# A change to a kernel

A Trainium2 kernel in raw Bass. Each change is traced through the code before it is run; then its result is given, and at the end why.

## The inputs

The reference program's inputs, by name, type and shape:

~~~text
x: float32 [16, 64, 512]
ctx_4096: float32 [16, 128, 512]
L0_xattn_Wq: float32 [512, 4096]
L0_xattn_Wk: float32 [512, 512]
L0_xattn_Wv: float32 [512, 512]
L0_xattn_Wo: float32 [4096, 512]
L0_attn_wq: float32 [512, 512]
L0_attn_wk: float32 [512, 512]
L0_attn_wv: float32 [512, 512]
L0_attn_wo: float32 [512, 512]
L0_ffn_router_weight: float32 [64, 512]
L0_ffn_router_bias: float32 [64]
L0_ffn_expert_bias: float32 [64, 512]
~~~

## The kernel

This version passes the check below. Parts that the changes do not touch are left out, as marked.

~~~python
from contextlib import ExitStack
import concourse.bass as bass
from concourse import mybir
import numpy as np
F32 = mybir.dt.float32
F32R = mybir.dt.float32r
ALU = mybir.AluOpType
ACT = mybir.ActivationFunctionType
AX = mybir.AxisListType
P = 128
D = 512
KT = D // P
B, NL, NC = 16, 64, 128
NK = NL + NC
TT = B * NL // P
# ... lines 16 to 18 left out
E = 64
# ... lines 20 to 22 left out
def wait_pos(eng, sem, value):
    if isinstance(value, int) and value <= 0:
        return
    eng.wait_ge(sem, value)
def wait_apart(eng, sem, value):
    if not isinstance(value, int):
# ... lines 29 to 35 left out
def load_wq(sp, env, c, i):
    wait_pos(sp, env["wq_low"], c - 1)
    row = (c // (2 * G)) * G + c % G
    sp.dma_start(env["wq_f"][:, i], env["wq"][bass.ds(row, 1)].rearrange("r p (k d) -> p (r k) d", k=KT))\
# ... lines 40 to 44 left out
def low_wq(dve, env, c, i):
    dve.wait_ge(env["wq_high"], c + 1)
    dve.tensor_tensor(env["wq_split"][1][:, i], env["wq_f"][:, i], env["wq_split"][0][:, i].bitcast(F32),
                      ALU.subtract).then_inc(env["wq_low"], 1)
def next_stage_views(env):
    xnT, q_all, wq_f, wq_split = env["xnT"], env["q_all"], env["wq_f"], env["wq_split"]
    env["c_w_f"] = [q_all[:, 0, i * KT:(i + 1) * KT, :] for i in range(2)]
    env["c_w"] = {name: [xnT[n][:, :, i * D:(i + 1) * D] for i in range(2)] for n, name in enumerate("kq")}
    env["c_rows"] = [q_all[:, 1, i, :] for i in range(G)]
    env["c_xn"], env["d_xn"] = (wq_f[:, i].rearrange("p k n -> p (k n)") for i in range(2))
    env["c_xT"], env["d_xT"] = ([w[:, i] for w in wq_split] for i in range(2))
# ... lines 56 to 61 left out
def c_low_slice(dve, env, n, k):
    high, low = (w[:, k, :] for w in env["c_w"]["kq"[n]])
    dve.wait_ge(env["c_w_high"], KT * n + k + 1)
    dve.tensor_tensor(low, env["c_w_f"][n][:, k, :], high.bitcast(F32), ALU.subtract).then_inc(env["c_w_low"], 1)
def c_weights_split(n):
    return KT * min(n + 1, 2) + max(n - 1, 0)
def c_tile(env, t):
    return env["x1"][:, bass.ds(t, 1), :].rearrange("p t d -> p (t d)")
# ... lines 70 to 74 left out
def c_inverse_deviation(pool, env, t):
    wait_apart(pool, env["c_stats_ready"], 2 * t + 2)
    pool.tensor_scalar(env["c_var"][:], env["c_mv"][:, 1:2], EPS, None, ALU.add).then_inc(env["c_var_ready"], 1)
# ... lines 78 to 80 left out
def c_normalised(dve, env, t):
    dve.wait_ge(env["c_rstd_ready"], t + 1)
    wait_pos(dve, env["c_xT_ps"], t)
    dve.tensor_scalar(env["c_xn"], c_tile(env, t), env["c_mv"][:, 0:1], env["c_rstd"][:], ALU.subtract, ALU.mult)\
        .then_inc(env["c_xn_ready"], 1)
def c_x_turned(pe, env, t, bank):
    pe.wait_ge(env["c_xn_ready"], t + 1)
    for k in range(KT):
        last = pe.transpose(bank[:, k * P:(k + 1) * P], env["c_xn"][:, k * P:(k + 1) * P], env["ident"][:])
    last.then_inc(env["c_xT_ps"], 1)
def c_high_x(act, env, t, bank):
    act.wait_ge(env["c_xT_ps"], t + 1)
    wait_pos(act, env["vp_ps"], t)
    act.activation(env["c_xT"][0].rearrange("p k n -> p (k n)"), bank[:], ACT.Copy).then_inc(env["c_xT_high"], 1)
def c_low_x(dve, env, t, bank):
    high, low = (a.rearrange("p k n -> p (k n)") for a in env["c_xT"])
    dve.wait_ge(env["c_xT_high"], t + 1)
    dve.tensor_tensor(low, bank[:], high.bitcast(F32), ALU.subtract).then_inc(env["c_xT_low"], 1)
def stage_keys_values(nc, env):
    ctx = ExitStack()
    with ctx:
        def sb(name, shape, dt=F32):
            return ctx.enter_context(nc.sbuf_tensor(name, shape, dt))
        def ps(name):
            return ctx.enter_context(nc.psum_tensor(name, [P, 512], F32))
        def sem(name):
            return ctx.enter_context(nc.semaphore(name))
        x1, xnT, ident = env["x1"], env["xnT"], env["ident"]
        wk_f = sb("wk_f", [P, KT, D])
        wv_f = sb("wv_f", [P, KT, D])
        wk = [sb(f"wk_{n}", [P, KT, D], F32R) for n in "hl"]
        wv = [sb(f"wv_{n}", [P, KT, D], F32R) for n in "hl"]
        ctx_f = [sb(f"ctx_f{i}", [P, KT, 2, NC]) for i in range(2)]
        seq = [[sb(f"seq{i}_{n}", [P, KT, 2 * NK], F32R) for n in "hl"] for i in range(2)]
# ... lines 115 to 119 left out
        xn = sb("a_xn", [P, 2, D])
# ... lines 121 to 125 left out
        ps_t = ps("a_ps_t")
        ps_k = [ps(f"a_ps_k{i}") for i in range(2)]
        ps_v = [ps(f"a_ps_v{i}") for i in range(3)]
# ... lines 129 to 151 left out
        def _(sp):
            def load(t, i):
                wait_pos(sp, xn_ready, t - 1)
                sp.dma_start(x1[:, bass.ds(t, 1), :], env["x"][bass.ds(t, 1)].rearrange("t p d -> p t d"))\
                    .then_inc(x_in[i], 16)
                wait_pos(sp, ctx_low, t - 1)
                sp.dma_start(ctx_f[i][:], env["ctxT"][bass.ds(t, 1)].rearrange("t p c -> p (t c)")
                             .rearrange("p (k b n) -> p k b n", k=KT, b=2)).then_inc(ctx_in[i], 16)
            def store(t, i):
                wait_apart(sp, k_out, HK * (t + 1))
                sp.wait_ge(v_out, 3 * (t + 1))
                sp.dma_start(env["kv_dram"][bass.ds(t, 1)].rearrange("t p c -> p (t c)"),
# ... lines 164 to 179 left out
        def _(pool):
            pool.memset(ident[:], 0.0).then_inc(ident_ready, 1)
            pool.wait_ge(ident_ready, 1)
            pool.affine_select(out=ident[:], in_=ident[:], compare_op=ALU.not_equal, fill=1.0, base=0,
                               pattern=[[-1, P]], channel_multiplier=1).then_inc(ident_ready, 1)
            pool.memset(minus_half[:], -0.5).then_inc(ident_ready, 1)
            def inverse_deviation(t, i):
                wait_apart(pool, ln_steps, 2 * t + 2)
                pool.tensor_scalar(var[:, i, :], mv[:, i, 1:2], EPS, None, ALU.add).then_inc(var_ready, 1)
                pool.wait_ge(var_ready, t + 1)
                pool.tensor_tensor(rstd[:, i, :], var[:, i, :], minus_half[:], ALU.pow).then_inc(rstd_ready, 1)
            def keep_latents(t, i):
                pool.wait_ge(lat_low, t + 1)
                for n in range(2):
                    last = pool.tensor_copy(xnT[n][:, :, bass.ds(t * P, P)], latents(seq[i][n]).bitcast(F32))
# ... lines 195 to 205 left out
        def _(act):
# ... lines 207 to 211 left out
            def split_latents(tb, i):
# ... lines 213 to 215 left out
                act.activation(latents(seq[i][0]), ps_t[:].rearrange("p (k n) -> p k n", k=KT),
# ... lines 217 to 225 left out
            for n, (f, _, _) in enumerate(weight_parts):
# ... lines 227 to 246 left out
        def _(dve):
            def layernorm(tb, i):
# ... lines 249 to 251 left out
                xt = x1[:, bass.ds(t, 1), :].rearrange("p t d -> p (t d)")
# ... lines 253 to 256 left out
                dve.tensor_scalar(xn[:, i, :], xt, mv[:, i, 0:1], rstd[:, i, :], ALU.subtract, ALU.mult)\
                    .then_inc(xn_ready, 1)
            def split_ctx(tb, i):
                t = 2 * tb + i
                dve.wait_ge(ctx_high, t + 1)
                dve.tensor_tensor(contexts(seq[i][1]), ctx_f[i][:], contexts(seq[i][0]).bitcast(F32),
                                  ALU.subtract).then_inc(ctx_low, 1)
            def split_latents(tb, i):
                t = 2 * tb + i
                dve.wait_ge(lat_high, t + 1)
                dve.tensor_tensor(latents(seq[i][1]), ps_t[:].rearrange("p (k n) -> p k n", k=KT),
                                  latents(seq[i][0]).bitcast(F32), ALU.subtract).then_inc(lat_low, 1)
# ... lines 269 to 276 left out
            for n, (f, _, _) in enumerate(weight_parts):
                high, low = split_parts[n]
                dve.wait_ge(w_high, n + 1)
                dve.tensor_tensor(low, f, high.bitcast(F32), ALU.subtract).then_inc(w_low, 1)
# ... lines 281 to 298 left out
        def _(pe):
            def transposes(t, i):
                pe.wait_ge(xn_ready, t + 1)
                wait_pos(pe, lat_low, t)
                for k in range(KT):
                    last = pe.transpose(ps_t[:, k * P:(k + 1) * P], xn[:, i, k * P:(k + 1) * P], ident[:])
# ... lines 305 to 349 left out
def stage_cross_attention(nc, env):
    ctx = ExitStack()
    with ctx:
        def sb(name, shape, dt=F32):
            return ctx.enter_context(nc.sbuf_tensor(name, shape, dt))
        def ps(name):
            return ctx.enter_context(nc.psum_tensor(name, [P, 512], F32))
        def sem(name):
            return ctx.enter_context(nc.semaphore(name))
# ... lines 359 to 364 left out
        x1, xnT, ident = env["x1"], env["xnT"], env["ident"]
        wq = env["wq_split"]
        wo_f = sb("wo_f", [P, 2, D])
        wo = [sb(f"wo_{n}", [P, WO_RING, D], F32R) for n in "hl"]
        kv_f = sb("kv_f", [P, 2, KV])
        kv = [sb(f"kv_{n}", [P, 2, KV], F32R) for n in "hl"]
        q_all = env["q_all"]
        q = [sb(f"q_{n}", [P, 2, G, NL], F32R) for n in "hl"]
        probs = [sb(f"probs{i}", [P, NL + 4 * NK]) for i in range(2)]
        pT_ctx = [sb(f"pT_ctx_{n}", [P, 512], F32R) for n in "hl"]
        pT_lat = [sb(f"pT_lat_{n}", [P, 512], F32R) for n in "hl"]
        oT = [sb(f"oT_{n}", [P, 2, G, P], F32R) for n in "hl"]
# ... lines 377 to 379 left out
        ps_q = [ps(f"ps_q{i}") for i in range(2)]
        ps_s = [ps(f"ps_s{i}") for i in range(2)]
        ps_tc, ps_tl, ps_o, ps_y = ps("ps_tc"), ps("ps_tl"), ps("ps_o"), ps("ps_y")
# ... lines 383 to 403 left out
        def _(sp):
            def load_kv(pair, i):
                wait_pos(sp, kv_low, pair - 1)
                t, h = pair % TT, pair // TT
                sp.dma_start(kv_f[:, i, :], env["kv_dram"][bass.ds(t, 1), :, bass.ds(h * KV, KV)]
# ... lines 409 to 428 left out
        def _(pool):
            def load_wo(w, i):
                wait_pos(pool, wo_low, w - 1)
                pool.dma_start(wo_f[:, i, :], env["wo"][bass.ds(w * HD, HD), :]).then_inc(wo_in[i], 16)
            def split_wo(w, i):
# ... lines 434 to 436 left out
                place = bass.ds(w % WO_RING, 1)
                pool.tensor_copy(wo[0][:, place, :], wo_f[:, i:i + 1, :]).then_inc(wo_high, 1)
                wait_apart(pool, wo_high, w + 1)
                pool.tensor_tensor(wo[1][:, place, :], wo_f[:, i:i + 1, :], wo[0][:, place, :].bitcast(F32),
                                   ALU.subtract).then_inc(wo_low, 1)
# ... lines 442 to 453 left out
        def step_queries(bi, k):
            return q_all[:, bass.ds((bi // 2) % 2, 1), :, bass.ds((bi % 2) * 4 * NL + k * NL, NL)]\
# ... lines 456 to 460 left out
        def tail_slice(bi, k):
            return 4 * bi + k - (STEPS - 2 * KT + 1) if isinstance(bi, int) else -1
        @block.scalar
        def _(act):
            def queries_out(c, i, parity, g):
                act.wait_ge(q_ps, c + 1)
                act.activation(q_all[:, bass.ds(parity, 1), bass.ds(g, 1), :].rearrange("p a g t -> p (a g t)"),
# ... lines 468 to 536 left out
        def _(dve):
            def low_kv(pair, i):
                dve.wait_ge(kv_high, pair + 1)
                dve.tensor_tensor(kv[1][:, i, :], kv_f[:, i, :], kv[0][:, i, :].bitcast(F32), ALU.subtract)\
                    .then_inc(kv_low, 1)
            def low_q(bi, k):
                dve.wait_ge(q_high, 4 * bi + k + 1)
                dve.tensor_tensor(q[1][:, k % 2], step_queries(bi, k), q[0][:, k % 2].bitcast(F32), ALU.subtract)\
# ... lines 545 to 552 left out
            def normalise(bi, k):
# ... lines 554 to 557 left out
                for j in range(4):
                    p = probs[i][:, NL + j * NK:NL + (j + 1) * NK]
                    last = dve.tensor_scalar(p, p, rsum[:, i, j:j + 1], None, ALU.mult)
                last.then_inc(probs_ready, 1)
            def low_probs(bi, k):
                n, rows = 4 * bi + k, slice(k % 2 * NL, k % 2 * NL + NL)
                dve.wait_ge(pT_high, 2 * n + 1)
                dve.tensor_tensor(pT_ctx[1][:], ps_tc[:], pT_ctx[0][:].bitcast(F32), ALU.subtract).then_inc(pT_low, 1)
                dve.wait_ge(pT_high, 2 * n + 2)
                dve.tensor_tensor(pT_lat[1][rows, :], ps_tl[rows, :], pT_lat[0][rows, :].bitcast(F32), ALU.subtract)\
                    .then_inc(pT_low, 1)
            def add_output(pair):
                dve.wait_ge(y_head, (pair + 1) * G)
                xt = x1[:, bass.ds(pair % TT, 1), :].rearrange("p t d -> p (t d)")
                dve.tensor_tensor(xt, ps_y[:], xt, ALU.add).then_inc(x_added, 1)
            def low_out(bi, k):
                dve.wait_ge(oT_high, 4 * bi + k + 1)
                cols = slice(k % 2 * NL, (k % 2 + 1) * NL)
                dve.tensor_tensor(oT[1][:, k // 2, :, cols], ps_o[:].rearrange("p (g t) -> p g t", g=G),
                                  oT[0][:, k // 2, :, cols].bitcast(F32), ALU.subtract).then_inc(oT_low, 1)
            def body(bi, wqs=4, first=False, last=False):
                for k in range(4):
                    row_max(bi, k)
                    if k % 2 and not first:
                        add_output(2 * bi + k // 2 - 2)
# ... lines 583 to 613 left out
            add_output(STEPS // 2 - 2)
            c_low_x(dve, env, 0, ps_q[0])
            c_low_slice(dve, env, 1, KT - 1)
            add_output(STEPS // 2 - 1)
        @block.tensor
        def _(pe):
# ... lines 620 to 623 left out
            def queries(c, i, half):
                pe.wait_ge(wq_low, c + 1)
                wait_pos(pe, q_out, c - 1)
                product(ps_q[i][:], [(wq[a][:, i, t, :], xnT[b][:, t, bass.ds(half * HT, HT)])
# ... lines 628 to 642 left out
            def transposes(bi, k):
# ... lines 644 to 646 left out
                for j in range(4):
                    start = NL + j * NK + (NL if s else 0)
                    last = pe.transpose(ps_tc[:, j * P:(j + 1) * P], probs[s][:, start:start + NC], ident[:])
                last.then_inc(pT_ps, 1)
                for j in range(4):
                    if s:
                        last = pe.transpose(ps_tl[:, j * P:(j + 1) * P], probs[s][:, j * NK:j * NK + P], ident[:])
                    else:
                        start = NL + j * NK + NC
                        last = pe.transpose(ps_tl[0:NL, j * P:(j + 1) * P], probs[s][:, start:start + NL], ident[:])
                last.then_inc(pT_ps, 1)
            def output_product(pair, i, heads):
                if 0 in heads:
                    pe.wait_ge(oT_low, 2 * (pair + 1))
                    wait_pos(pe, x_added, pair)
                for g in heads:
                    w = pair // TT * G + g
                    pe.wait_ge(wo_low, w + 1)
                    for n, (a, b) in enumerate(PASSES):
                        last = pe.matmul(ps_y[:], oT[a][:, i, g, :], wo[b][:, bass.ds(w % WO_RING, 1), :]
                                         .rearrange("p w d -> p (w d)"), start=(g == 0 and n == 0),
                                         stop=(g == G - 1 and n == 2))
                    last.then_inc(y_head, 1)
# ... lines 670 to 682 left out
            def body(bi, next_queries=True, first=False, last=False):
                for k in range(4):
# ... lines 685 to 687 left out
                    if not (first and k < 3):
                        output_product(pair, i, range(head, head + 3))
                    transposes(bi, k)
                    if not (first and k < 3):
                        output_product(pair, i, range(head + 3, head + 4))
# ... lines 693 to 705 left out
            output_product(STEPS // 2 - 2, 0, range(G // 2, G))
            output_product(STEPS // 2 - 1, 1, range(G))
def stage_self_attention_and_experts(nc, env):
    ctx = ExitStack()
    with ctx:
        def sb(name, shape, dt=F32):
            return ctx.enter_context(nc.sbuf_tensor(name, shape, dt))
        def ps(name):
            return ctx.enter_context(nc.psum_tensor(name, [P, 512], F32))
        def sem(name):
            return ctx.enter_context(nc.semaphore(name))
        x1, ident, minus_half = env["x1"], env["ident"], env["minus_half"]
# ... lines 718 to 720 left out
        w = dict(env["c_w"], **{n: [sb(f"c_w{n}_{p}", [P, KT, D], F32R) for p in "hl"] for n in "vo"})
        ident_r = sb("ident_r", [P, P], F32R)
        cmask_f, cmask = sb("c_mask_f", [P, D]), sb("c_mask", [P, D], F32R)
        bmask = sb("c_bmask", [P, 4])
        cos, sin = sb("c_cos", [P, SD]), sb("c_sin", [P, SD])
        xT = env["c_xT"]
        rows = iter(env["c_rows"])
        rot_a, rot_b = ({n: next(rows) for n in "kq"} for _ in range(2))
        kT = [sb(f"c_kT_{p}", [P, 4, P], F32R) for p in "hl"]
        qz = [[sb(f"qz{i}_{p}", [P, 4, 2, P], F32R) for p in "hl"] for i in range(2)]
        kblk = [[sb(f"kblk{s}_{p}", [P, 4, 4, NL], F32R) for p in "hl"] for s in range(2)]
        v_f, v_swap = next(rows), next(rows)
        vz = [[sb(f"vz{i}_{p}", [P, 2, D], F32R) for p in "hl"] for i in range(2)]
        probs = [next(rows) for _ in range(2)]
        nmax, psum_p, rsum = (sb(n, [P, 2, 8]) for n in ("c_nmax", "c_psum", "c_rsum"))
        pT = [sb(f"c_pT_{p}", [P, 4, P], F32R) for p in "hl"]
        oT = [sb(f"c_oT_{p}", [P, 2, 4, P], F32R) for p in "hl"]
        ps_t = ps("c_ps_t")
        ps_p = [ps(f"c_ps_p{i}") for i in range(2)]
        ps_s = [ps(f"c_ps_s{i}") for i in range(2)]
        ps_pt = ps("c_ps_pt")
        ps_o = ps("c_ps_o")
        rw = [sb(f"rw_{p}", [P, KT, E], F32R) for p in "hl"]
        eb = [sb(f"eb_{p}", [E, D], F32R) for p in "hl"]
# ... lines 745 to 757 stand in the diff
        tables = sem("c_tables")
        qz_zeroed, vz_zeroed = sem("qz_zeroed"), [sem("vz_zeroed0"), sem("vz_zeroed1")]
        xT_low = env["c_xT_low"]
        kp_ps, qp_ps, vp_ps = sem("kp_ps"), sem("qp_ps"), env["vp_ps"]
        k_turned, q_turned = sem("k_turned"), sem("q_turned")
        k_rot, q_rot = sem("k_rot"), sem("q_rot")
        kT_ps, kT_high, kT_low = sem("c_kT_ps"), sem("c_kT_high"), sem("c_kT_low")
        qT_ps, qz_high, qz_low = sem("c_qT_ps"), sem("c_qz_high"), sem("c_qz_low")
        kblk_ready = sem("kblk_ready")
        v_out = sem("v_out_c")
        v_swapped = sem("v_swapped")
        vz_high, vz_low = sem("vz_high"), sem("vz_low")
        vz_even = sem("vz_even")
        s_ps, max_ready = sem("c_s_ps"), sem("c_max_ready")
        exp_done, rsum_ready = sem("c_exp_done"), sem("c_rsum_ready")
        probs_ready = sem("c_probs_ready")
# ... lines 774 to 780 stand in the diff
        d_xT_ps, d_xT_high, d_xT_low = sem("d_xT_ps"), sem("d_xT_high"), sem("d_xT_low")
        l_ps = sem("l_ps")
        steps = sem("d_steps")
        d_exp_done = sem("d_exp_done")
        chosen_ready = sem("chosen_ready")
        wT_ps, wT_high, wT_low = sem("wT_ps"), sem("wT_high"), sem("wT_low")
        d_y_ps, y_part, y_ready = sem("d_y_ps"), sem("y_part"), sem("y_ready")
        block = ctx.enter_context(nc.Block())
        def tile(t):
            return x1[:, bass.ds(t, 1), :].rearrange("p t d -> p (t d)")
        def is_last(t):
            return isinstance(t, int) and t == TT - 1
        def has_two_after(t):
            return not isinstance(t, int) or t < TT - 2
        def run(eng, slot):
            def two_tiles(tb):
                for i in range(2):
                    for o in range(4):
                        slot(2 * tb + i, i, o)
            two_tiles(0)
            with eng.Fori(1, TT // 2 - 1) as tb:
                two_tiles(tb)
# ... lines 803 to 808 stand in the diff
            rows = slice(h * NL, (h + 1) * NL)
            src = (v_f if j == h else v_swap)[rows, :]
            def heads(a):
                return a.rearrange("p (g h d) -> p g h d", h=2, d=SD)[:, :, h, :]
            return [heads(vz[i][p][rows, j, :]) for p in range(2)], heads(src)
        def own_columns(a):
            return a[:].rearrange("p o j (c n) -> p o (j c) n", c=2)[:, :, 0:4:3, :]
        def batches(a):
            return a[:].rearrange("p (o j n) -> p o j n", o=4, j=2)
        def output_block(o, q):
            rows = slice(32 * q, 32 * q + 32)
            return rows, ps_o[rows, :].rearrange("p (j q n) -> p j q n", j=2, q=4)[:, :, q, :]
        @block.sync
        def _(sp):
            for i, (dst, src) in enumerate(((cos, "cos"), (sin, "sin"), (bmask, "bmask"), (cmask_f, "cmask"))):
                if i == 3:
                    c_load_w(sp, env, 2)
                sp.dma_start(dst[:], env[src]).then_inc(table_in[i], 16)
            c_load_w(sp, env, 3)
            sp.dma_start(rbias[:], env["router_bias"].unsqueeze(0).broadcast_to([P, E])).then_inc(table_in[4], 16)
            def swap(t):
                sp.wait_ge(v_out, t + 1)
                wait_pos(sp, vz_low, t)
                for h in range(2):
                    sp.dma_start(v_swap[h * NL:(h + 1) * NL, :], v_f[(1 - h) * NL:(2 - h) * NL, :])\
# ... lines 834 to 840 stand in the diff
            sp.dma_start(w_f[0][:, :, 0:E], env["router_wT"].rearrange("(k p) e -> p k e", p=P)).then_inc(w_in[4], 16)
            sp.wait_ge(w_low, c_weights_split(3))
            sp.dma_start(w_f[1][0:E, 0, :], env["expert_bias"]).then_inc(w_in[5], 16)
            swap(2)
            with sp.Fori(3, TT) as t:
                swap(t)
# ... lines 847 to 853 stand in the diff
                wait_apart(pool, d_stats_ready, 2 * t + 2)
                pool.tensor_scalar(d_var[:], d_mv[:, 1:2], EPS, None, ALU.add).then_inc(d_var_ready, 1)
                pool.wait_ge(d_var_ready, t + 1)
                pool.tensor_tensor(d_rstd[:], d_var[:], minus_half[:], ALU.pow).then_inc(d_rstd_ready, 1)
            def rotate(t, n, turned, rot):
                pool.wait_ge(turned, t + 1)
                pool.tensor_tensor(rot_a[n][:], rot_a[n][:], rot_b[n][:], ALU.add).then_inc(rot, 1)
            def spread_keys(t, s):
                pool.wait_ge(kT_low, t + 1)
                wait_pos(pool, s_ps, 2 * (2 * t + s - 1))
                for p in range(2):
                    k = kT[p][:, 2 * s:2 * s + 2, :].rearrange("p a (j n) -> p (a j) n", j=2).bitcast(F32)
                    last = pool.tensor_tensor(kblk[s][p][:], k.unsqueeze(2).broadcast_to([P, 4, 4, NL]),
                                              bmask[:].unsqueeze(1).unsqueeze(3).broadcast_to([P, 4, 4, NL]), ALU.mult)
                last.then_inc(kblk_ready, 1)
            def low_values(t, i):
                pool.wait_ge(vz_high, t + 1)
                for h in range(2):
# ... lines 872 to 874 left out
                    for j in range(2):
                        dst, src = value_block(i, j, h)
                        last = pool.tensor_tensor(dst[1], src, dst[0].bitcast(F32), ALU.subtract)
# ... lines 878 to 893 left out
            def slot(t, i, o):
                if o == 0 and has_experts(t):
                    d_inverse_deviation(t - 2)
                if is_last(t):
# ... lines 898 to 913 left out
        def _(act):
            def copy(out, in_):
                return act.activation(out, in_, ACT.Copy)
            def split_w(n):
                act.wait_ge(w_in[n], 16)
                copy(w[names[n]][0][:], w_f[n % 2]).then_inc(w_high, 1)
            def high_k(t):
                act.wait_ge(kT_ps, t + 1)
                wait_pos(act, kblk_ready, 2 * t)
                copy(kT[0][:].rearrange("p k n -> p (k n)"), ps_t[:]).then_inc(kT_high, 1)
            def high_q(t, i):
                act.wait_ge(qT_ps, t + 1)
                wait_pos(act, s_ps, 4 * (t - 1))
                act.activation(own_columns(qz[i][0]), batches(ps_t), ACT.Copy, scale=SCALE).then_inc(qz_high, 1)
            def values_out(t):
                act.wait_ge(vp_ps, t + 1)
                wait_pos(act, vz_low, t)
                copy(v_f[:], ps_p[0][:]).then_inc(v_out, 1)
            def high_values(t, i):
                act.wait_ge(v_swapped, 32 * (t + 1))
                if isinstance(t, int) and t < 2:
                    act.wait_ge(vz_zeroed[i], 1)
                wait_pos(act, o_ps, 4 * (t - 1))
                for j in range(2):
                    for h in range(2):
                        dst, src = value_block(i, j, h)
                        last = copy(dst[0], src)
# ... lines 941 to 949 left out
            def high_probs(m):
                act.wait_ge(pT_ps, m + 1)
                wait_pos(act, o_ps, m)
                copy(pT[0][:].rearrange("p k n -> p (k n)"), ps_pt[:]).then_inc(pT_high, 1)
            def high_out(t, i, o):
                m = 4 * t + o
                act.wait_ge(o_ps, m + 1)
                if o == 0:
                    wait_pos(act, y_ps, t - 1)
                for q in range(4):
                    rows, src = output_block(o, q)
# ... lines 961 to 977 stand in the diff
            copy(ident_r[:], ident[:]).then_inc(tables, 1)
            split_w(2)
            act.wait_ge(qz_zeroed, 1)
            high_q(0, 0)
            c_high_x(act, env, 1, ps_t)
            values_out(0)
            exponential(0, 0)
            high_values(0, 0)
            exponential(1, 1)
            def slot(t, i, o):
                m = 4 * t + o
                more = not is_last(t)
                high_probs(m)
                if o == 1 and has_experts(t):
# ... lines 992 to 997 stand in the diff
                    high_values(t + 1, 1 - i)
                if not (isinstance(m, int) and m == 0):
                    high_out(*before(t, i, o))
                if o == 1 and more:
                    high_q(t + 1, 1 - i)
                if o == 2 and has_two_after(t):
                    c_high_x(act, env, t + 2, ps_t)
                if o == 2 and has_experts(t):
                    d_exponential(t - 2)
                if more or o < 2:
                    exponential(m + 2, o % 2)
                if o == 0 and more:
                    high_k(t + 1)
                if isinstance(m, int) and m == 2:
                    split_w(3)
                if isinstance(m, int) and m == 5:
                    act.wait_ge(w_in[4], 16)
                    copy(rw[0][:], w_f[0][:, :, 0:E]).then_inc(w_high, 1)
                    act.wait_ge(w_in[5], 16)
# ... lines 1017 to 1026 stand in the diff
                return dve.tensor_tensor(out, a, b.bitcast(F32), ALU.subtract)
            def low_w(n):
                dve.wait_ge(w_high, c_weights_split(n))
                sub(w[names[n]][1][:], w_f[n % 2], w[names[n]][0][:]).then_inc(w_low, 1)
            def flat(a):
                return a[:].rearrange("p k n -> p (k n)")
            def turn(t, n, proj, bank, turned, rot_T):
                dve.wait_ge(proj, t + 1)
                wait_pos(dve, rot_T, t)
                heads = "p (h d) -> p h d"
                dve.tensor_tensor(rot_a[n][:].rearrange(heads, d=SD), bank[:].rearrange(heads, d=SD),
                                  cos[:].unsqueeze(1).broadcast_to([P, D // SD, SD]), ALU.mult)
                pairs = "p (h c e) -> p h c e"
                for e in range(2):
                    last = dve.tensor_tensor(
                        rot_b[n][:].rearrange(pairs, c=SD // 2, e=2)[:, :, :, e],
                        bank[:].rearrange(pairs, c=SD // 2, e=2)[:, :, :, 1 - e],
                        sin[:].rearrange("p (c e) -> p c e", e=2)[:, :, e].unsqueeze(1)
                        .broadcast_to([P, D // SD, SD // 2]), ALU.mult)
                last.then_inc(turned, 1)
            def low_k(t):
                dve.wait_ge(kT_high, t + 1)
                sub(flat(kT[1]), ps_t[:], flat(kT[0])).then_inc(kT_low, 1)
            def low_q(t, i):
                dve.wait_ge(qz_high, t + 1)
                for o in range(4):
                    last = dve.scalar_tensor_tensor(own_columns(qz[i][1])[:, o], batches(ps_t)[:, o], SCALE,
                                                    own_columns(qz[i][0])[:, o].bitcast(F32), ALU.mult, ALU.subtract)
# ... lines 1055 to 1062 left out
            def divide_by_sum(m, b):
# ... lines 1064 to 1066 left out
                dve.tensor_tensor(heads(probs[b]), heads(probs[b]), per_head(rsum, b), ALU.mult)\
                    .then_inc(probs_ready, 1)
            def low_probs(m):
                dve.wait_ge(pT_high, m + 1)
                sub(flat(pT[1]), ps_pt[:], flat(pT[0])).then_inc(pT_low, 1)
            def low_out(t, i, o):
                m = 4 * t + o
                dve.wait_ge(oT_high, m + 1)
                for q in range(4):
                    rows, src = output_block(o, q)
                    dst = [oT[p][rows, i, o, :].rearrange("p (j n) -> p j n", j=2) for p in range(2)]
                    last = sub(dst[1], src, dst[0])
                last.then_inc(oT_low, 1)
            def add_output(t):
                dve.wait_ge(y_ps, t + 1)
                dve.tensor_tensor(tile(t), ps_p[1][:], tile(t), ALU.add).then_inc(x_added, 1)
            def d_statistics(t):
                wait_apart(dve, x_added, t + 1)
                dve.bn_stats(d_stats[:], tile(t)).then_inc(d_stats_ready, 1)
                wait_apart(dve, d_stats_ready, 2 * t + 1)
# ... lines 1087 to 1100 stand in the diff
                def step(n, instruction):
                    instruction.then_inc(steps, 1)
                    wait_apart(dve, steps, 7 * t + n)
                dve.wait_ge(d_exp_done, t + 1)
                step(3, dve.reciprocal(d_rsum[:], d_psum[:]))
# ... lines 1106 to 1122 stand in the diff
                dve.wait_ge(table_in[i], 16)
            turn(0, "k", kp_ps, ps_p[0], k_turned, kT_ps)
            dve.memset(vz[0][0][:].bitcast(F32), 0.0)
            turn(0, "q", qp_ps, ps_p[1], q_turned, qT_ps)
            dve.memset(vz[0][1][:].bitcast(F32), 0.0).then_inc(vz_zeroed[0], 1)
            low_k(0)
            low_w(2)
            dve.wait_ge(qz_zeroed, 1)
            low_q(0, 0)
            c_low_x(dve, env, 1, ps_t)
            row_max(0, 0)
            row_max(1, 1)
            divide_by_sum(0, 0)
            turn(1, "k", kp_ps, ps_p[0], k_turned, kT_ps)
            def slot(t, i, o):
                m = 4 * t + o
                more = not is_last(t)
                if o == 1 and more:
                    low_k(t + 1)
                if more or o < 3:
                    divide_by_sum(m + 1, (o + 1) % 2)
                low_probs(m)
                if has_experts(t):
                    if o == 0:
                        d_normalised(t - 2)
                    if o == 1:
                        d_low_x(t - 2)
                    if o == 2:
                        d_logits(t - 2)
                    if o == 3:
# ... lines 1153 to 1159 stand in the diff
                if o == 0 and has_two_after(t):
                    c_statistics(dve, env, t + 2)
                if o == 0 and more:
                    turn(t + 1, "q", qp_ps, ps_p[1], q_turned, qT_ps)
                if o == 1 and more:
                    low_q(t + 1, 1 - i)
                if o == 1 and has_two_after(t):
                    c_normalised(dve, env, t + 2)
                if o == 2 and has_two_after(t):
                    c_low_x(dve, env, t + 2, ps_t)
                if o == 2 and has_experts(t):
# ... lines 1171 to 1178 stand in the diff
                    low_w(3)
                if isinstance(m, int) and m == 5:
                    dve.wait_ge(w_high, c_weights_split(4))
                    sub(rw[1][:], w_f[0][:, :, 0:E], rw[0][:]).then_inc(w_low, 1)
                    dve.wait_ge(w_high, c_weights_split(5))
                    sub(eb[1][:], w_f[1][0:E, 0, :], eb[0][:]).then_inc(w_low, 1)
# ... lines 1185 to 1200 stand in the diff
                for k in range(KT):
                    last = pe.transpose(ps_t[:, k * P:(k + 1) * P], src[:, k * P:(k + 1) * P], ident[:])
                last.then_inc(done, 1)
            def project(n, bank, done):
                ops = [(a, b, k) for a, b in PASSES for k in range(KT)]
                for c, (a, b, k) in enumerate(ops):
                    last = pe.matmul(bank[:], xT[a][:, k, :], w[n][b][:, k, :], start=(c == 0),
                                     stop=(c == len(ops) - 1))
                last.then_inc(done, 1)
            def x_turned(t):
                wait_pos(pe, qz_low, t)
                c_x_turned(pe, env, t, ps_t)
# ... lines 1213 to 1222 left out
            def k_turn(t):
                pe.wait_ge(k_rot, t + 1)
                pe.wait_ge(xT_low, t + 1)
                turn_tile(rot_a["k"], kT_ps)
            def q_turn(t):
                pe.wait_ge(q_rot, t + 1)
                pe.wait_ge(kT_low, t + 1)
                turn_tile(rot_a["q"], qT_ps)
# ... lines 1231 to 1245 left out
            def probs_turned(m, b):
                pe.wait_ge(probs_ready, m + 1)
                wait_pos(pe, pT_low, m)
                for q in range(4):
                    last = pe.transpose(ps_pt[:, q * P:(q + 1) * P], probs[b][:, q * P:(q + 1) * P], ident[:])
# ... lines 1251 to 1258 left out
                    for c, (a, b) in enumerate(PASSES):
                        last = pe.matmul(ps_o[:, j * 256:(j + 1) * 256], vz[i][a][:, j, o * P:(o + 1) * P],
                                         pT[b][:, :, j * NL:(j + 1) * NL], start=(c == 0), stop=(c == 2))
                last.then_inc(o_ps, 1)
            def output_product(t, i):
                pe.wait_ge(oT_low, 4 * (t + 1))
                if isinstance(t, int) and t + 3 > TT:
                    pe.wait_ge(x_added, t)
                else:
                    pe.wait_ge(q_turned, t + 3)
                for c, (a, b, k) in enumerate([(a, b, k) for a, b in PASSES for k in range(4)]):
# ... lines 1270 to 1292 stand in the diff
            q_project(0)
            k_turn(0)
            q_turn(0)
            x_turned(1)
            pe.wait_ge(w_low, c_weights_split(2))
            v_project(0)
            pe.wait_ge(tables, 1)
            scores(0, 0, 0)
            scores(0, 0, 1)
            k_project(1)
            def slot(t, i, o):
                more = not is_last(t)
                if o >= 2 and isinstance(t, int) and t == 1:
                    pe.wait_ge(w_low, c_weights_split(3 if o == 2 else 5))
                probs_turned(4 * t + o, o % 2)
                if o == 3 and has_experts(t):
                    d_w_turned(t - 2)
                if o < 2:
                    scores(t, i, o + 2)
                elif more:
                    scores(t + 1, 1 - i, o - 2)
                if o == 0 and more:
                    q_project(t + 1)
                    k_turn(t + 1)
                if o == 1 and more:
                    q_turn(t + 1)
                    v_project(t + 1)
# ... lines 1320 to 1329 stand in the diff
                    d_x_turned(t - 2)
                if o == 1 and has_experts(t):
                    router(t - 2)
# ... lines 1333 to 1343 stand in the diff
            return ctx.enter_context(nc.sbuf_tensor(name, shape, dt))
        def sem(name):
            return ctx.enter_context(nc.semaphore(name))
        env["ident"] = sb("ident", [P, P])
        env["minus_half"] = sb("minus_half", [P, 1])
        env["x1"] = sb("x1", [P, TT, D])
        env["kv_stored"] = [sem(f"kv_stored{i}") for i in range(2)]
        env["wq_in"] = [sem(f"wq_in{i}") for i in range(2)]
        env["wq_high"], env["wq_low"] = sem("wq_high"), sem("wq_low")
        env["q_ps"] = sem("q_ps")
        env["xnT"] = [sb(f"xnT_{n}", [P, KT, TT * P], F32R) for n in "hl"]
        env["wq_f"] = sb("wq_f", [P, 2, KT, HD])
        env["wq_split"] = [sb(f"wq_{n}", [P, 2, KT, HD], F32R) for n in "hl"]
# ... lines 1357 to 1371 left out
def kernel(**inputs):
# ... lines 1373 to 1375 left out
    order = np.arange(D).reshape(2, 2, 2, 4, SD).transpose(0, 2, 1, 3, 4).reshape(-1)
    half = np.arange(P) % NL
    angle = np.outer(half, 1.0 / 10000.0 ** (np.arange(0, SD, 2).astype(np.float32) / SD)).astype(np.float32)
    arrays = dict(
        x=a["x"].reshape(TT, P, D),
# ... lines 1381 to 1393 left out
    env = {n: nc.dram_tensor(f"in_{n}", v.shape, mybir.dt.from_np(v.dtype), kind="ExternalInput").ap()
           for n, v in arrays.items()}
    env["kv_dram"] = nc.dram_tensor("kv_dram", (TT, P, HK * KV), F32, kind="Internal").ap()
    env["out"] = nc.dram_tensor("out", (TT, P, D), F32, kind="ExternalOutput").ap()
    build(nc, **env)
    r = run_bass_kernel_spmd(nc, [{f"in_{n}": v for n, v in arrays.items()}], core_ids=[0])
    return r.results[0]["out"].reshape(B, NL, D)
~~~

## The check

Each version is built for the chip and then run in the instruction-level simulator with its race detector on. The run must end, and the outputs must be finite and agree with the reference within bounds. A version can fail by a data race, a semaphore race, a deadlock, NaN or inf, wrong values, a read of memory that it has not written, or a refusal by the build. The simulator fills memory that was never written with NaN and refuses most reads of bytes that still belong to an earlier tile. The race detector takes semaphore waits and drains, with what follows from them, as order. Queue order serves between TensorE's matmuls and transposes, except in the row-tile case below; on another engine it does not order a compute instruction's write after an earlier compute instruction's read, whatever the distance. It also counts as data races, when nothing orders them, two engines on one PSUM bank and 32-partition quadrant, reads included; two matmuls from different row tiles of one tiling mode into one bank and quadrant; and two Pool instructions in which different Q7 cores both read or both write the same 16 partitions, the cores being counted from each operand's start partition. A wait on an engine's compute instruction covers its earlier compute instructions. Most reads of SBUF or PSUM bytes last written under another tensor's name are refused, padding included.

## Change 1, to the kernel above

~~~diff
--- before.py
+++ after.py
@@ -745,13 +745,12 @@
         rbias = sb("rbias", [P, E])
         d_stats, d_mv = sb("d_stats", [P, 6]), sb("d_mv", [P, 2])
         d_var, d_rstd = sb("d_var", [P, 1]), sb("d_rstd", [P, 1])
-        d_xn, d_xT = env["d_xn"], env["d_xT"]
         logits, d_probs, rest, chosen = (sb(n, [P, E]) for n in ("logits", "d_probs", "rest", "chosen"))
         d_nmax, d_psum, d_rsum, wsum = (sb(n, [P, 1]) for n in ("d_nmax", "d_psum", "d_rsum", "wsum"))
         top = sb("top", [P, 8])
-        wT = [sb(f"wT_{p}", [E, P], F32R) for p in "hl"]
-        y = sb("y", [P, D])
-        ps_d = ps("ps_d")
+        wT = [[sb(f"wT{i}_{p}", [E, P], F32R) for p in "hl"] for i in range(2)]
+        d_own = dict(stored=sem("d_stored"), xn=env["d_xn"], xT=env["d_xT"], wT=wT[0], y=sb("y", [P, D])[:], bank=ps("ps_d"))
+        d_spare = dict(stored=sem("d_spare_stored"), xn=env["c_xn"], xT=env["c_xT"], wT=wT[1], y=rot_a["k"], bank=ps_t)
         w_in = env["c_w_in"]
         table_in = [sem(f"c_table_in{i}") for i in range(5)]
         w_high, w_low = env["c_w_high"], env["c_w_low"]
@@ -774,7 +773,6 @@
         pT_ps, pT_high, pT_low = sem("c_pT_ps"), sem("c_pT_high"), sem("c_pT_low")
         o_ps, oT_high, oT_low = sem("c_o_ps"), sem("c_oT_high"), sem("c_oT_low")
         y_ps, x_added = sem("c_y_ps"), sem("c_x_added")
-        d_stored = sem("d_stored")
         d_stats_ready = sem("d_stats_ready")
         d_var_ready, d_rstd_ready = sem("d_var_ready"), sem("d_rstd_ready")
         d_xn_ready = sem("d_xn_ready")
@@ -803,6 +801,12 @@
             two_tiles(TT // 2 - 1)
         def has_experts(t):
             return not isinstance(t, int) or t >= 2
+        def experts_buffers(t):
+            return d_spare if isinstance(t, int) and t == TT - 2 else d_own
+        def used_before(t):
+            if not isinstance(t, int) or t < TT - 2:
+                return t
+            return 0 if t == TT - 2 else TT - 2
         def before(t, i, o):
             return (t, i, o - 1) if o else (t - 1, 1 - i, 3)
         def value_block(i, j, h):
@@ -834,7 +838,9 @@
                         .then_inc(v_swapped, 16)
             def store(t):
                 sp.wait_ge(y_ready, t + 1)
-                sp.dma_start(env["out"][bass.ds(t, 1)].rearrange("t p d -> p (t d)"), y[:]).then_inc(d_stored, 16)
+                d = experts_buffers(t)
+                sp.dma_start(env["out"][bass.ds(t, 1)].rearrange("t p d -> p (t d)"), d["y"])\
+                    .then_inc(d["stored"], 16)
             swap(0)
             swap(1)
             sp.wait_ge(w_low, c_weights_split(2))
@@ -847,7 +853,8 @@
                 store(t - 3)
             for t in range(TT - 3, TT):
                 store(t)
-            sp.wait_ge(d_stored, 16 * TT)
+            sp.wait_ge(d_own["stored"], 16 * (TT - 1))
+            sp.wait_ge(d_spare["stored"], 16)
         @block.gpsimd
         def _(pool):
             def d_inverse_deviation(t):
@@ -961,17 +968,19 @@
                     last = copy(oT[0][rows, i, o, :].rearrange("p (j n) -> p j n", j=2), src)
                 last.then_inc(oT_high, 1)
             def d_high_x(t):
+                d = experts_buffers(t)
                 act.wait_ge(d_xT_ps, t + 1)
-                wait_pos(act, l_ps, t)
-                copy(d_xT[0].rearrange("p k n -> p (k n)"), ps_d[:]).then_inc(d_xT_high, 1)
+                wait_pos(act, l_ps, used_before(t))
+                copy(d["xT"][0].rearrange("p k n -> p (k n)"), d["bank"][:]).then_inc(d_xT_high, 1)
             def d_exponential(t):
                 act.wait_ge(steps, 7 * t + 2)
                 act.activation(d_probs[:], logits[:], ACT.Exp, bias=d_nmax[:], accum_out=d_psum[:])\
                     .then_inc(d_exp_done, 1)
             def d_high_w(t):
+                d = experts_buffers(t)
                 act.wait_ge(wT_ps, t + 1)
-                wait_pos(act, d_y_ps, t)
-                copy(wT[0][:], ps_d[0:E, 0:P]).then_inc(wT_high, 1)
+                wait_pos(act, d_y_ps, used_before(t))
+                copy(d["wT"][0][:], d["bank"][0:E, 0:P]).then_inc(wT_high, 1)
             high_k(0)
             act.wait_ge(table_in[3], 16)
             copy(cmask[:], cmask_f[:])
@@ -992,6 +1001,8 @@
                     d_high_x(t - 2)
                 if o == 3 and has_experts(t):
                     d_high_w(t - 2)
+                if o == 3 and is_last(t):
+                    d_high_x(t - 1)
                 if o == 2 and more:
                     values_out(t + 1)
                 if o == 3 and more:
@@ -1017,10 +1028,11 @@
                     copy(eb[0][:], w_f[1][0:E, 0, :]).then_inc(w_high, 1)
             run(act, slot)
             high_out(TT - 1, 1, 3)
-            for t in range(TT - 2, TT):
-                d_high_x(t)
-                d_exponential(t)
-                d_high_w(t)
+            d_exponential(TT - 2)
+            d_high_w(TT - 2)
+            d_high_x(TT - 1)
+            d_exponential(TT - 1)
+            d_high_w(TT - 1)
         @block.vector
         def _(dve):
             def sub(out, a, b):
@@ -1087,14 +1099,16 @@
                 dve.bn_aggr(d_mv[:], d_stats[:]).then_inc(d_stats_ready, 1)
             def d_normalised(t):
                 dve.wait_ge(d_rstd_ready, t + 1)
-                dve.tensor_scalar(d_xn, tile(t), d_mv[:, 0:1], d_rstd[:], ALU.subtract, ALU.mult)\
+                dve.tensor_scalar(experts_buffers(t)["xn"], tile(t), d_mv[:, 0:1], d_rstd[:], ALU.subtract, ALU.mult)\
                     .then_inc(d_xn_ready, 1)
             def d_low_x(t):
+                d = experts_buffers(t)
                 dve.wait_ge(d_xT_high, t + 1)
-                sub(d_xT[1].rearrange("p k n -> p (k n)"), ps_d[:], d_xT[0].rearrange("p k n -> p (k n)")).then_inc(d_xT_low, 1)
+                sub(d["xT"][1].rearrange("p k n -> p (k n)"), d["bank"][:], d["xT"][0].rearrange("p k n -> p (k n)"))\
+                    .then_inc(d_xT_low, 1)
             def d_logits(t):
                 dve.wait_ge(l_ps, t + 1)
-                dve.tensor_tensor(logits[:], ps_d[:, 0:E], rbias[:], ALU.add).then_inc(steps, 1)
+                dve.tensor_tensor(logits[:], experts_buffers(t)["bank"][:, 0:E], rbias[:], ALU.add).then_inc(steps, 1)
                 dve.wait_ge(steps, 7 * t + 1)
                 dve.tensor_reduce(d_nmax[:], logits[:], AX.X, ALU.max, negate=True).then_inc(steps, 1)
             def d_choose(t):
@@ -1106,17 +1120,21 @@
                 step(4, dve.tensor_scalar(d_probs[:], d_probs[:], d_rsum[:], None, ALU.mult))
                 step(5, dve.max(top[:], d_probs[:]))
                 step(6, dve.match_replace(rest[:], top[:], d_probs[:], 0.0))
+                wait_pos(dve, wT_ps, t)
                 dve.tensor_tensor(chosen[:], d_probs[:], rest[:], ALU.subtract).then_inc(chosen_ready, 1)
                 step(7, dve.tensor_reduce(wsum[:], top[:], AX.X, ALU.add))
-                wait_pos(dve, d_stored, 16 * t)
-                dve.scalar_tensor_tensor(y[:], d_xn, wsum[:], tile(t), ALU.mult, ALU.add).then_inc(y_part, 1)
+                d = experts_buffers(t)
+                wait_pos(dve, d["stored"], 16 * used_before(t))
+                dve.scalar_tensor_tensor(d["y"], d["xn"], wsum[:], tile(t), ALU.mult, ALU.add).then_inc(y_part, 1)
             def d_low_w(t):
+                d = experts_buffers(t)
                 dve.wait_ge(wT_high, t + 1)
-                sub(wT[1][:], ps_d[0:E, 0:P], wT[0][:]).then_inc(wT_low, 1)
+                sub(d["wT"][1][:], d["bank"][0:E, 0:P], d["wT"][0][:]).then_inc(wT_low, 1)
             def d_add(t):
+                d = experts_buffers(t)
                 dve.wait_ge(d_y_ps, t + 1)
                 dve.wait_ge(y_part, t + 1)
-                dve.tensor_tensor(y[:], y[:], ps_d[:], ALU.add).then_inc(y_ready, 1)
+                dve.tensor_tensor(d["y"], d["y"], d["bank"][:], ALU.add).then_inc(y_ready, 1)
             c_statistics(dve, env, 1)
             c_normalised(dve, env, 1)
             for i in range(2):
@@ -1153,7 +1171,7 @@
                         d_low_w(t - 2)
                 if not (isinstance(m, int) and m == 0):
                     low_out(*before(t, i, o))
-                if o == 3 and not (isinstance(t, int) and t == 0):
+                if o == (1 if is_last(t) else 3) and not (isinstance(t, int) and t == 0):
                     add_output(t - 1)
                 if more or o < 2:
                     row_max(m + 2, o % 2)
@@ -1171,8 +1189,12 @@
                     d_choose(t - 2)
                 if o == 3 and has_experts(t):
                     d_add(t - 2)
-                if o == 3 and not (isinstance(t, int) and t == 0):
+                if o == (1 if is_last(t) else 3) and not (isinstance(t, int) and t == 0):
                     d_statistics(t - 1)
+                if o == 2 and is_last(t):
+                    d_normalised(t - 1)
+                if o == 3 and is_last(t):
+                    d_low_x(t - 1)
                 if o == 3 and has_two_after(t):
                     turn(t + 2, "k", kp_ps, ps_p[0], k_turned, kT_ps)
                 if isinstance(m, int) and m == 2:
@@ -1185,16 +1207,18 @@
                     dve.wait_ge(table_in[4], 16)
             run(dve, slot)
             low_out(TT - 1, 1, 3)
-            for t in range(TT - 2, TT):
-                if t == TT - 1:
-                    add_output(t)
-                    d_statistics(t)
-                d_normalised(t)
-                d_low_x(t)
-                d_logits(t)
-                d_choose(t)
-                d_low_w(t)
-                d_add(t)
+            d_logits(TT - 2)
+            d_choose(TT - 2)
+            add_output(TT - 1)
+            d_statistics(TT - 1)
+            d_low_w(TT - 2)
+            d_normalised(TT - 1)
+            d_add(TT - 2)
+            d_low_x(TT - 1)
+            d_logits(TT - 1)
+            d_choose(TT - 1)
+            d_low_w(TT - 1)
+            d_add(TT - 1)
         @block.tensor
         def _(pe):
             def turn_tile(src, done):
@@ -1270,23 +1294,27 @@
                     last = pe.matmul(ps_p[1][:], oT[a][:, i, k, :], w["o"][b][:, k, :], start=(c == 0), stop=(c == 11))
                 last.then_inc(y_ps, 1)
             def d_x_turned(t):
+                d = experts_buffers(t)
                 pe.wait_ge(d_xn_ready, t + 1)
-                wait_pos(pe, y_ready, t)
+                wait_pos(pe, y_ready, used_before(t))
                 for k in range(KT):
-                    last = pe.transpose(ps_d[:, k * P:(k + 1) * P], d_xn[:, k * P:(k + 1) * P], ident[:])
+                    last = pe.transpose(d["bank"][:, k * P:(k + 1) * P], d["xn"][:, k * P:(k + 1) * P], ident[:])
                 last.then_inc(d_xT_ps, 1)
             def router(t):
+                d = experts_buffers(t)
                 pe.wait_ge(d_xT_low, t + 1)
                 for c, (a, b, k) in enumerate([(a, b, k) for a, b in PASSES for k in range(KT)]):
-                    last = pe.matmul(ps_d[:, 0:E], d_xT[a][:, k, :], rw[b][:, k, :], start=(c == 0), stop=(c == 11))
+                    last = pe.matmul(d["bank"][:, 0:E], d["xT"][a][:, k, :], rw[b][:, k, :], start=(c == 0),
+                                     stop=(c == 11))
                 last.then_inc(l_ps, 1)
             def d_w_turned(t):
                 wait_apart(pe, chosen_ready, t + 1)
-                pe.transpose(ps_d[0:E, 0:P], chosen[:], ident[:]).then_inc(wT_ps, 1)
+                pe.transpose(experts_buffers(t)["bank"][0:E, 0:P], chosen[:], ident[:]).then_inc(wT_ps, 1)
             def d_output(t):
+                d = experts_buffers(t)
                 pe.wait_ge(wT_low, t + 1)
                 for c, (a, b) in enumerate(PASSES):
-                    last = pe.matmul(ps_d[:], wT[a][:], eb[b][:], start=(c == 0), stop=(c == 2))
+                    last = pe.matmul(d["bank"][:], d["wT"][a][:], eb[b][:], start=(c == 0), stop=(c == 2))
                 last.then_inc(d_y_ps, 1)
             pe.wait_ge(w_low, c_weights_split(1))
             k_project(0)
@@ -1320,10 +1348,16 @@
                 if o == 2:
                     if has_two_after(t):
                         x_turned(t + 2)
-                    if not (isinstance(t, int) and t == 0):
+                    if not (isinstance(t, int) and t == 0 or is_last(t)):
                         output_product(t - 1, 1 - i)
+                if o == 0 and is_last(t):
+                    output_product(t - 1, 1 - i)
                 if o == 3 and has_experts(t):
                     d_output(t - 2)
+                if o == 2 and is_last(t):
+                    d_x_turned(t - 1)
+                if o == 3 and is_last(t):
+                    router(t - 1)
                 if o == 3 and has_two_after(t):
                     k_project(t + 2)
                 if o == 0 and has_experts(t):
@@ -1333,11 +1367,12 @@
                 outputs(t, i, o)
             run(pe, slot)
             output_product(TT - 1, 1)
-            for t in range(TT - 2, TT):
-                d_x_turned(t)
-                router(t)
-                d_w_turned(t)
-                d_output(t)
+            d_w_turned(TT - 2)
+            d_x_turned(TT - 1)
+            d_output(TT - 2)
+            router(TT - 1)
+            d_w_turned(TT - 1)
+            d_output(TT - 1)
 def build(nc, **env):
     with ExitStack() as ctx:
         def sb(name, shape, dt=F32):
~~~

### Trace

1. The diff, hunk by hunk, with TT = 8.
 - Buffers: `wT` becomes two pairs. `d_own` keeps `d_xn`, `d_xT`, `wT[0]`, `y`, `ps_d`, `d_stored`. `d_spare` takes `c_xn`, `c_xT`, `wT[1]`, `rot_a["k"]`, `ps_t` and a new semaphore.
 - Helpers: `experts_buffers(t)` is spare only for integer 6; `used_before` gives t below 6, 0 for 6, 6 for 7.
 - SP: `store` picks the set; the final waits become 112 and 16.
 - ACT: `d_high_x(6)` moves to slot 7.3; the tail is unrolled.
 - DVE: `add_output(6)` and `d_statistics(6)` move from 7.3 to 7.1; `d_normalised(6)` goes to 7.2, `d_low_x(6)` to 7.3; `d_choose` gains a `wT_ps` wait; the tail is interleaved.
 - PE: `output_product(6)` moves from 7.2 to 7.0; `d_x_turned(6)` goes to 7.2, `router(6)` to 7.3; the tail is interleaved.

2. Operands. `rot_a["k"]` is an AP of `q_all`, already used as a [128, 512] VectorE operand; `y[:]` is also an AP, so `d["y"]` works unindexed. `c_xn` and `c_xT` are sibling halves of the tensors holding `d_xn` and `d_xT`, so shapes and dtypes match. `ps_t` is a full bank like `ps_d`. `rot_a` and `ps_t` are defined above the dicts. SBUF grows by two 512-byte rows, 1 KiB per partition; the total cannot be formed. One semaphore is added.

3. Which t are symbolic? `run` makes tiles 0, 1 and 6, 7 integers and 2 to 5 symbolic. Slots 6 and 7 call experts for 4 and 5 (own set); only `t - 1` = 6 is spare. The loop therefore keeps its old counts. The new `wait_pos(dve, wT_ps, t)` needs t turns: `d_w_turned(t-1)` stands in PE's preceding o == 3, before `d_choose(t)` at o == 2. It is reachable, and 0 on the first trip.

4. Can `output_product(6)` run at 7.0? It waits `oT_low` >= 28 and, since 6 + 3 > 8, `x_added` >= 6. `low_out(6,·,3)` is in DVE 7.0, behind `low_probs(28)` and `d_normalised(5)`. PE has already issued `probs_turned(28)`, ACT 7.0 does `high_probs(28)` and `high_out(6,·,3)` from `o_ps` 28 of PE 6.3, and `d_statistics(5)` was in DVE 6.3. `x_added` 6 is also from DVE 6.3, so `ps_p[1]` has been read. The operand half is `1 - i` = 0, correct for tile 6. This closes.

5. DVE 7.1: `add_output(6)` waits `y_ps` 7 from PE 7.0. `d_statistics(6)` then overwrites `d_mv`, which `d_normalised(5)` read on the same engine; does anything order that write after the read? `d_low_x(5)`, earlier in 7.1, waits `d_xT_high` 6, which follows `d_xT_ps` 6 and `d_xn_ready` 6. Pool's read of `d_mv` for tile 5 is behind `d_rstd_ready` 6. Pool's rewrite of `d_rstd` waits `d_stats_ready` 14. Closed by `dve.wait_ge(d_xT_high, t + 1)`.

6. DVE 7.2: `d_normalised(6)` waits `d_rstd_ready` 7. Pool's lines for the last tile are left out; the diff leaves them untouched, and Pool's input now comes earlier. It writes `c_xn`; the last reader was `c_x_turned(7)` in PE 5.2, and DVE's `c_low_x(7)` waited for its copy. No hazard.

7. PE 7.2: `d_x_turned(6)` writes `ps_t`, waiting `d_xn_ready` 7 and no `y_ready`. Is the bank free? Its last use is `q_turn(7)` at 6.1, read by ACT `high_q(7)` and DVE `low_q(7)`. `low_q(7)` waits `qz_high` 8 and precedes `d_normalised(6)`, so both reads are covered. PE sits here before `outputs(7,1,2)`: DVE 7.2 needs `probs_turned(30)`, `router(5)` of 7.1, `o_ps` 30 of 7.1 and ACT's `d_exponential(5)`, none behind that point. `d_choose(5)` also needs 80 on `d_stored`, from stores 0 to 4, and `wT_ps` 5. No cycle.

8. Slot 7.3. ACT `d_high_x(6)` waits `d_xT_ps` 7 and no `l_ps`; it overwrites `c_xT[0]`, read last by tile 7's projections, all earlier PE work, so `d_xT_ps` covers them. `d_low_x(6)` follows `d_xT_high` 7. PE does `d_w_turned(5)`, `d_output(5)`, `router(6)`, then `outputs(7,1,3)`. DVE does `low_probs(31)`, `d_low_w(5)`, `low_out(7,1,2)`, `d_add(5)`, `d_low_x(6)`; ACT does `high_probs(31)`, `d_high_w(5)`, `d_high_x(6)`, `high_out(7,1,2)`, the last needing `o_ps` 31 from 7.2. Everything before `router(6)` is satisfied. `router(6)` overwrites part of `ps_t` after `d_xT_low` 7, hence after both readers.

9. Tail, tile 6. DVE: `low_out(7,1,3)`, then `d_logits(6)`, whose `logits` write follows ACT's read via `d_exp_done` 6. `steps` stands at 42, then 43 and 44, matching `7 * t + 1` and ACT's `7 * t + 2`. `d_choose(6)` needs `wT_ps` 6 (done) and writes `rot_a["k"]`. Its last readers were `k_turn(7)` on PE; DVE's `low_k(7)` waited on what followed it. The stored wait is 0, right for a first use of that set.

10. Does the tail interleave without a cycle? PE: `output_product(7)` needs `oT_low` 32 and `x_added` 7, both available. `d_w_turned(6)` needs `chosen_ready` 7. DVE meanwhile passes `add_output(7)` on `y_ps` 8 and `d_statistics(7)`, then `d_low_w(6)` through ACT `d_high_w(6)`. `d_normalised(7)` releases `d_x_turned(7)`. PE's `d_output(6)` needs `wT_low` 7, already given. `d_add(6)` gets `d_y_ps` 7 and `y_part` 7. ACT `d_high_x(7)`, DVE `d_low_x(7)` and PE `router(7)` follow in matching order. Tile 7's expert steps keep this order.

11. Reuse by tile 7 of tile 5's set, with `used_before(7)` = 6. `y_ready` 6 is `d_add(5)`; `l_ps` 6 is `router(5)`; `d_y_ps` 6 is `d_output(5)`. Each counts exactly the last own use. `d_mv` rewritten by `d_statistics(7)`: `d_low_x(6)` already waited for a PE result behind `d_xn_ready` 7. `wsum` and `chosen` for tile 7 follow `y_part` 7 and `wT_ps` 7 waits. `logits` follows `d_exp_done` 7.

12. Stores. Does 96 on `d_stored` mean six own stores? Tiles 0 to 5 are own, so 16 × 6 = 96 is exact, and store 6 counts elsewhere. Final 112 is tiles 0 to 5 and 7; spare 16 is tile 6. The Trainium skill's DMA page warns that increments from two DMAs sharing a semaphore can mix below the total. Here `d_choose` takes the full count before the own `y` is refilled, so the next own store cannot yet be in flight.

13. Weighing: no fault is found. The riskiest new access is the tile 6 transpose into `ps_t` with its `y_ready` wait dropped to 0. It is closed by `pe.wait_ge(d_xn_ready, t + 1)`, which follows `low_q(7)` on VectorE. The unprinted Pool tail and the 1 KiB growth are residual doubts. The forecast is that the version passes.

Verdict before the run: it passes the check (chance of passing: 88 in 100).

### Result

The version passed the check.

## Why change 1 passed

A near version failed with a semaphore race:

~~~text
SemaphoreRace: DVE (I-6073) waits for semaphore $212 d_stored >= 96, which can be met by SP (I-4359) (incremented it to 96) and also by SP (I-4361) (incremented it to 112): on hardware the wait may pass after either.
~~~

From that version to this one:

~~~diff
--- before.py
+++ after.py
@@ -750,6 +750,6 @@
         top = sb("top", [P, 8])
         wT = [[sb(f"wT{i}_{p}", [E, P], F32R) for p in "hl"] for i in range(2)]
-        d_own = dict(xn=env["d_xn"], xT=env["d_xT"], wT=wT[0], y=sb("y", [P, D])[:], bank=ps("ps_d"))
-        d_spare = dict(xn=env["c_xn"], xT=env["c_xT"], wT=wT[1], y=rot_a["k"], bank=ps_t)
+        d_own = dict(stored=sem("d_stored"), xn=env["d_xn"], xT=env["d_xT"], wT=wT[0], y=sb("y", [P, D])[:], bank=ps("ps_d"))
+        d_spare = dict(stored=sem("d_spare_stored"), xn=env["c_xn"], xT=env["c_xT"], wT=wT[1], y=rot_a["k"], bank=ps_t)
         w_in = env["c_w_in"]
         table_in = [sem(f"c_table_in{i}") for i in range(5)]
@@ -774,5 +774,4 @@
         o_ps, oT_high, oT_low = sem("c_o_ps"), sem("c_oT_high"), sem("c_oT_low")
         y_ps, x_added = sem("c_y_ps"), sem("c_x_added")
-        d_stored = sem("d_stored")
         d_stats_ready = sem("d_stats_ready")
         d_var_ready, d_rstd_ready = sem("d_var_ready"), sem("d_rstd_ready")
@@ -840,6 +839,7 @@
             def store(t):
                 sp.wait_ge(y_ready, t + 1)
-                sp.dma_start(env["out"][bass.ds(t, 1)].rearrange("t p d -> p (t d)"), experts_buffers(t)["y"])\
-                    .then_inc(d_stored, 16)
+                d = experts_buffers(t)
+                sp.dma_start(env["out"][bass.ds(t, 1)].rearrange("t p d -> p (t d)"), d["y"])\
+                    .then_inc(d["stored"], 16)
             swap(0)
             swap(1)
@@ -854,5 +854,6 @@
             for t in range(TT - 3, TT):
                 store(t)
-            sp.wait_ge(d_stored, 16 * TT)
+            sp.wait_ge(d_own["stored"], 16 * (TT - 1))
+            sp.wait_ge(d_spare["stored"], 16)
         @block.gpsimd
         def _(pool):
@@ -1105,5 +1106,5 @@
                 dve.wait_ge(d_xT_high, t + 1)
                 sub(d["xT"][1].rearrange("p k n -> p (k n)"), d["bank"][:], d["xT"][0].rearrange("p k n -> p (k n)"))\
-                   .then_inc(d_xT_low, 1)
+                    .then_inc(d_xT_low, 1)
             def d_logits(t):
                 dve.wait_ge(l_ps, t + 1)
@@ -1124,5 +1125,5 @@
                 step(7, dve.tensor_reduce(wsum[:], top[:], AX.X, ALU.add))
                 d = experts_buffers(t)
-                wait_pos(dve, d_stored, 16 * used_before(t))
+                wait_pos(dve, d["stored"], 16 * used_before(t))
                 dve.scalar_tensor_tensor(d["y"], d["xn"], wsum[:], tile(t), ALU.mult, ALU.add).then_inc(y_part, 1)
             def d_low_w(t):
~~~

The place most easily broken is the reuse of the single own `y` by tile 7, the last of eight (`TT` = 8). `d_choose(7)` must not overwrite it until store 5 has finished reading it. The count is `16 * used_before(7)` = 96.

In the near version all stores incremented one `d_stored`. Tile 6 stores from `rot_a["k"]`, so `store(6)` needs only `y_ready` 7. `d_add(6)` gives that before DVE reaches the wait in `d_choose(7)`. Store 6 can thus be in flight beside store 5. The message names both increments: one SP DMA to 96 and another to 112, with the wait on 96 open to either. They are most likely stores 5 and 6.

Here `.then_inc(d["stored"], 16)` and `wait_pos(dve, d["stored"], 16 * used_before(t))` use the set's own semaphore. Tiles 0 to 5 make exactly 96. The next own store is store 7, which follows `y_ready` 8 and so follows the wait. The closing waits count 112 and 16.

The deciding rule stands in the message and in the Trainium skill's DMA page: two DMAs in flight on one semaphore can fill a count before the earlier one has landed.

On a chip. No chip run of this version is shown, and a pass in the simulator leaves that open.

The trace in hindsight. The forecast was right. Step 12 decided it: it asked whether 96 means six own stores, cited the mixing of increments, and closed on store 6 counting elsewhere and on the next own store being behind the wait. Step 13 ranked the `ps_t` transpose as riskiest, while the near run broke at the semaphore; the closing line given for `ps_t` holds in the code. Steps 5 and 6 leaned on left-out Pool lines for the last tile, and step 2 could not form the space total. The pass settles those doubts for the build and the simulator only.

To carry over. When a change gives one tile a spare buffer so that its store no longer waits for the previous store, check whether both DMAs increment one semaphore that a wait reads below its final count; where the later increment is ordered after neither that wait nor the increments it counts, count each buffer's stores on its own semaphore.
